# Tie-breaking rule in the build-time list scheduler that interleaves the pipeline streams

A Trainium2 kernel in raw Bass, reviewed for correctness before it was run.

## The reference

~~~python
import numpy as np
import jax
import jax.numpy as jnp
def _softmax(x, axis=-1):
    return jax.nn.softmax(x, axis=axis)
def _gelu(x):
    return jax.nn.gelu(x, approximate=True)
def _silu(x):
    return jax.nn.silu(x)
def _sigmoid(x):
    return jax.nn.sigmoid(x)
def _layernorm(x, axis=-1, eps=1e-05):
    m = jnp.mean(x, axis=axis, keepdims=True)
    v = jnp.var(x, axis=axis, keepdims=True)
    return (x - m) / jnp.sqrt(v + eps)
def _scatter_add(tgt, idx, src, axis=0):
    return tgt.at[idx].add(src)
def _segment_sum(src, seg, n):
    return jax.ops.segment_sum(src, seg, n)
kernel_name = 'mk_adaln_attn_ffn_d1_seqx_r4_3160bf'
def setup_inputs(seed: int=0):
    np.random.seed(seed)
    _w = jnp.asarray
    def _rec_inputs():
        import jax
        import jax.numpy as jnp
        _rk = jax.random.key(seed)
        x = -0.0003929 + 0.9999 * jax.random.normal(jax.random.fold_in(_rk, 1), (8, 512, 256), jnp.float32)
        _lenS = 512 - jax.random.randint(jax.random.fold_in(_rk, 7), (8,), 0, max(1, 512 // 4) + 1, jnp.int32)
        _lenS2 = 512 - jax.random.randint(jax.random.fold_in(_rk, 8), (8,), 0, max(1, 512 // 4) + 1, jnp.int32)
        itok_B_0_7 = jax.random.randint(jax.random.fold_in(_rk, 11), (8,), 0, 8, jnp.int32)
        condB_tauraws = -5.74692 + 0.777674 * jax.random.normal(jax.random.fold_in(_rk, 12), (8,), jnp.float32)
        cond_256 = -0.000235209 + 0.019331 * jax.random.normal(jax.random.fold_in(_rk, 13), (8, 64), jnp.float32)
        condB_bn2 = jnp.zeros((8,), jnp.float32)
        cond_1024 = -4.10585e-05 + 0.0199478 * jax.random.normal(jax.random.fold_in(_rk, 15), (8, 256), jnp.float32)
        return (x, itok_B_0_7, condB_tauraws, cond_256, condB_bn2, cond_1024)
    x, itok_B_0_7, condB_tauraws, cond_256, condB_bn2, cond_1024 = _rec_inputs()
    def _L0_cond_setup():
        import jax, jax.numpy as jnp
        import numpy as np
        S, O, H = (8, 256, 256)
        B, N = (32, 128)
        key = jax.random.key(seed)
        k1, k2, k3, k4 = jax.random.split(key, 4)
        x = jax.random.normal(k1, (B, N, H), dtype=jnp.float32)
        subject_id = jax.random.randint(k2, (B,), 0, S)
        wbound = jnp.sqrt(2.0 / 6.0) * jnp.sqrt(3.0 / H)
        weight = jax.random.uniform(k3, (S, O, H), minval=-wbound, maxval=wbound, dtype=jnp.float32)
        bbound = 1.0 / jnp.sqrt(H)
        bias = jax.random.uniform(k4, (S, O), minval=-bbound, maxval=bbound, dtype=jnp.float32)
        return {'x': x, 'subject_id': subject_id, 'weight': weight, 'bias': bias}
    _L0_cond_all = _L0_cond_setup()
    _L0_cond_in = {k: v for k, v in _L0_cond_all.items() if k in ('weight', 'bias')}
    del _L0_cond_all
    def _L0_attn_setup():
        import jax, jax.numpy as jnp
        import numpy as np
        EMBED_DIM = 256
        NUM_HEADS = 16
        HEAD_DIM = EMBED_DIM // NUM_HEADS
        BATCH = 2
        SEQ = 512
        BASE = 10000.0
        EPS = 1e-05
        def _lrpe(t, theta, offset=0):
            n = t.shape[-2]
            idx = (jnp.arange(n) + offset).reshape(1, -1, 1).astype(theta.dtype)
            ang = theta * idx
            return jnp.concatenate([t * jnp.cos(ang), t * jnp.sin(ang)], axis=-1)
        key = jax.random.key(seed)
        ks = jax.random.split(key, 8)
        d, h, hd = (EMBED_DIM, NUM_HEADS, HEAD_DIM)
        s = d ** (-0.5)
        x = jax.random.normal(ks[0], (BATCH, SEQ, d), dtype=jnp.float32)
        Wq = jax.random.normal(ks[1], (d, d), dtype=jnp.float32) * s
        Wk = jax.random.normal(ks[2], (d, d), dtype=jnp.float32) * s
        Wv = jax.random.normal(ks[3], (d, d), dtype=jnp.float32) * s
        Wo = jax.random.normal(ks[4], (d, d), dtype=jnp.float32) * s
        G1 = jax.random.normal(ks[5], (d, hd), dtype=jnp.float32) * s
        G2 = jax.random.normal(ks[6], (hd, d), dtype=jnp.float32) * hd ** (-0.5)
        gamma = jnp.ones((d,), jnp.float32)
        beta = jnp.zeros((d,), jnp.float32)
        theta = jnp.asarray((BASE ** (-2.0 / (h * hd) * np.arange(h * hd))).reshape(h, 1, hd), dtype=jnp.float32)
        return {'x': x, 'Wq': Wq, 'Wk': Wk, 'Wv': Wv, 'Wo': Wo, 'G1': G1, 'G2': G2, 'gamma': gamma, 'beta': beta, 'theta': theta}
    _L0_attn_all = _L0_attn_setup()
    _L0_attn_in = {k: v for k, v in _L0_attn_all.items() if k in ('Wq', 'Wk', 'Wv', 'Wo', 'G1', 'G2', 'gamma', 'beta', 'theta')}
    del _L0_attn_all
    def _L0_cond2_setup():
        import jax, jax.numpy as jnp
        import numpy as np
        import math
        B, T, E, D = (4, 512, 256, 4)
        def _tau_init(t):
            a = 0.1 ** (1.0 / max(t - 1, 1))
            tt = -math.log(max(a, 1e-10))
            return math.log(math.exp(tt) - 1 + 1e-10)
        def causal_ema(b, tau_raw):
            alpha = jnp.exp(-jax.nn.softplus(tau_raw)).astype(b.dtype)
            def step(h, bt):
                h = alpha * h + bt
                return (h, h)
            h0 = jnp.zeros((b.shape[0], b.shape[2]), b.dtype)
            _, hs = jax.lax.scan(step, h0, jnp.swapaxes(b, 0, 1))
            return jnp.swapaxes(hs, 0, 1)
        key = jax.random.key(seed)
        ks = jax.random.split(key, 10)
        s = 0.02
        return {'x': jax.random.normal(ks[0], (B, T, E), jnp.float32), 'tau_ctx': jnp.float32(_tau_init(max(T // 2, 4))), 'tau_raws': jnp.array([_tau_init(max(T // 2 ** i, 2)) for i in range(D)], jnp.float32), 'Wg': jax.random.normal(ks[1], (E, 2 * E), jnp.float32) * s, 'bg': jnp.full((E,), -0.5, jnp.float32), 'Wn1': jax.random.normal(ks[2], (E // 4, E), jnp.float32) * s, 'bn1': jnp.zeros((E // 4,), jnp.float32), 'Wn2': jax.random.normal(ks[3], (D, E // 4), jnp.float32) * s, 'bn2': jnp.zeros((D,), jnp.float32), 'blend': jax.random.normal(ks[4], (D, E), jnp.float32) * s, 'Wsoma': jax.random.normal(ks[5], (E, E), jnp.float32) * s, 'bsoma': jnp.zeros((E,), jnp.float32), 'Wtemp': jax.random.normal(ks[6], (E, E), jnp.float32) * s, 'btemp': jnp.zeros((E,), jnp.float32), 'Wout': jax.random.normal(ks[7], (E, E), jnp.float32) * s, 'gamma': jnp.ones((E,), jnp.float32), 'beta': jnp.zeros((E,), jnp.float32)}
    _L0_cond2_all = _L0_cond2_setup()
    _L0_cond2_in = {k: v for k, v in _L0_cond2_all.items() if k in ('tau_ctx', 'Wg', 'bg', 'Wn1', 'bn1', 'Wsoma', 'bsoma', 'Wtemp', 'btemp', 'Wout', 'gamma', 'beta')}
    del _L0_cond2_all
    def _L0_ffn_setup():
        import jax, jax.numpy as jnp
        import numpy as np
        HIDDEN = 256
        INNER = 1024
        def _weight_quant(w):
            scale = 1.0 / jnp.clip(jnp.mean(jnp.abs(w)), 1e-05)
            wq = jnp.clip(jnp.round(w * scale), -1.0, 1.0) / scale
            return w + jax.lax.stop_gradient(wq - w)
        def _act_quant(x):
            scale = 127.0 / jnp.clip(jnp.max(jnp.abs(x), axis=-1, keepdims=True), 1e-05)
            xq = jnp.clip(jnp.round(x * scale), -128.0, 127.0) / scale
            return x + jax.lax.stop_gradient(xq - x)
        def _bitlinear(x, w):
            return jnp.einsum('bsi,oi->bso', _act_quant(x), _weight_quant(w))
        key = jax.random.key(seed)
        k0, k1, k2, k3 = jax.random.split(key, 4)
        x = jax.random.normal(k0, (4, 512, HIDDEN), dtype=jnp.float32)
        w_gate = jax.random.normal(k1, (INNER, HIDDEN), dtype=jnp.float32) / np.sqrt(HIDDEN)
        w_up = jax.random.normal(k2, (INNER, HIDDEN), dtype=jnp.float32) / np.sqrt(HIDDEN)
        w_down = jax.random.normal(k3, (HIDDEN, INNER), dtype=jnp.float32) / np.sqrt(INNER)
        return {'x': x, 'w_gate': w_gate, 'w_up': w_up, 'w_down': w_down}
    _L0_ffn_all = _L0_ffn_setup()
    _L0_ffn_in = {k: v for k, v in _L0_ffn_all.items() if k in ('w_gate', 'w_up', 'w_down')}
    del _L0_ffn_all
    return {'x': x, 'itok_B_0_7': itok_B_0_7, 'condB_tauraws': condB_tauraws, 'cond_256': cond_256, 'condB_bn2': condB_bn2, 'cond_1024': cond_1024, 'L0_cond_weight': _L0_cond_in['weight'], 'L0_cond_bias': _L0_cond_in['bias'], 'L0_attn_Wq': _L0_attn_in['Wq'], 'L0_attn_Wk': _L0_attn_in['Wk'], 'L0_attn_Wv': _L0_attn_in['Wv'], 'L0_attn_Wo': _L0_attn_in['Wo'], 'L0_attn_G1': _L0_attn_in['G1'], 'L0_attn_G2': _L0_attn_in['G2'], 'L0_attn_gamma': _L0_attn_in['gamma'], 'L0_attn_beta': _L0_attn_in['beta'], 'L0_attn_theta': _L0_attn_in['theta'], 'L0_cond2_tau_ctx': _L0_cond2_in['tau_ctx'], 'L0_cond2_Wg': _L0_cond2_in['Wg'], 'L0_cond2_bg': _L0_cond2_in['bg'], 'L0_cond2_Wn1': _L0_cond2_in['Wn1'], 'L0_cond2_bn1': _L0_cond2_in['bn1'], 'L0_cond2_Wsoma': _L0_cond2_in['Wsoma'], 'L0_cond2_bsoma': _L0_cond2_in['bsoma'], 'L0_cond2_Wtemp': _L0_cond2_in['Wtemp'], 'L0_cond2_btemp': _L0_cond2_in['btemp'], 'L0_cond2_Wout': _L0_cond2_in['Wout'], 'L0_cond2_gamma': _L0_cond2_in['gamma'], 'L0_cond2_beta': _L0_cond2_in['beta'], 'L0_ffn_w_gate': _L0_ffn_in['w_gate'], 'L0_ffn_w_up': _L0_ffn_in['w_up'], 'L0_ffn_w_down': _L0_ffn_in['w_down']}
def reference(x, itok_B_0_7, condB_tauraws, cond_256, condB_bn2, cond_1024, L0_cond_weight, L0_cond_bias, L0_attn_Wq, L0_attn_Wk, L0_attn_Wv, L0_attn_Wo, L0_attn_G1, L0_attn_G2, L0_attn_gamma, L0_attn_beta, L0_attn_theta, L0_cond2_tau_ctx, L0_cond2_Wg, L0_cond2_bg, L0_cond2_Wn1, L0_cond2_bn1, L0_cond2_Wsoma, L0_cond2_bsoma, L0_cond2_Wtemp, L0_cond2_btemp, L0_cond2_Wout, L0_cond2_gamma, L0_cond2_beta, L0_ffn_w_gate, L0_ffn_w_up, L0_ffn_w_down):
    import jax
    import jax.numpy as jnp
    def _L0_cond_ref(x, subject_id, weight, bias):
        import jax, jax.numpy as jnp
        import numpy as np
        S, O, H = (8, 256, 256)
        B, N = (32, 128)
        W = weight[subject_id]
        b = bias[subject_id]
        y = jnp.einsum('bnh,boh->bno', x, W) + b[:, None, :]
        return y
    def _L0_attn_ref(x, Wq, Wk, Wv, Wo, G1, G2, gamma, beta, theta):
        import jax, jax.numpy as jnp
        import numpy as np
        EMBED_DIM = 256
        NUM_HEADS = 16
        HEAD_DIM = EMBED_DIM // NUM_HEADS
        BATCH = 2
        SEQ = 512
        BASE = 10000.0
        EPS = 1e-05
        def _lrpe(t, theta, offset=0):
            n = t.shape[-2]
            idx = (jnp.arange(n) + offset).reshape(1, -1, 1).astype(theta.dtype)
            ang = theta * idx
            return jnp.concatenate([t * jnp.cos(ang), t * jnp.sin(ang)], axis=-1)
        b, n, d = x.shape
        h, hd = (NUM_HEADS, HEAD_DIM)
        q = jax.nn.silu(x @ Wq)
        k = jax.nn.silu(x @ Wk)
        v = x @ Wv
        split = lambda t: t.reshape(b, n, h, hd).transpose(0, 2, 1, 3)
        q, k, v = (split(q), split(k), split(v))
        q = _lrpe(q, theta)
        k = _lrpe(k, theta)
        mask = jnp.tril(jnp.ones((n, n), dtype=x.dtype))
        energy = jnp.einsum('bhnd,bhmd->bhnm', q, k) * mask
        out = jnp.einsum('bhnm,bhmd->bhnd', energy, v)
        out = out.transpose(0, 2, 1, 3).reshape(b, n, d)
        out = out @ Wo
        gate = jax.nn.sigmoid(x @ G1 @ G2)
        out = out * gate
        mu = jnp.mean(out, axis=-1, keepdims=True)
        var = jnp.var(out, axis=-1, keepdims=True)
        out = (out - mu) / jnp.sqrt(var + EPS) * gamma + beta
        return out
    def _L0_cond2_ref(x, tau_ctx, tau_raws, Wg, bg, Wn1, bn1, Wn2, bn2, blend, Wsoma, bsoma, Wtemp, btemp, Wout, gamma, beta):
        import jax, jax.numpy as jnp
        import numpy as np
        import math
        B, T, E, D = (4, 512, 256, 4)
        def _tau_init(t):
            a = 0.1 ** (1.0 / max(t - 1, 1))
            tt = -math.log(max(a, 1e-10))
            return math.log(math.exp(tt) - 1 + 1e-10)
        def causal_ema(b, tau_raw):
            alpha = jnp.exp(-jax.nn.softplus(tau_raw)).astype(b.dtype)
            def step(h, bt):
                h = alpha * h + bt
                return (h, h)
            h0 = jnp.zeros((b.shape[0], b.shape[2]), b.dtype)
            _, hs = jax.lax.scan(step, h0, jnp.swapaxes(b, 0, 1))
            return jnp.swapaxes(hs, 0, 1)
        ctx = causal_ema(x, tau_ctx)
        gate_in = jnp.concatenate([x, ctx], axis=-1)
        wg = jax.nn.sigmoid(jnp.einsum('btc,ec->bte', gate_in, Wg) + bg)
        gated = x * wg
        h1 = jax.nn.gelu(jnp.einsum('btc,hc->bth', x, Wn1) + bn1, approximate=False)
        mod = 0.5 + jax.nn.sigmoid(jnp.einsum('bth,dh->btd', h1, Wn2) + bn2)
        traces = jax.vmap(lambda tau, m: causal_ema(gated * m[..., None], tau))(tau_raws, jnp.moveaxis(mod, -1, 0))
        blend_w = jax.nn.softmax(blend, axis=0)
        temporal = jnp.einsum('dbtc,dc->btc', traces, blend_w)
        gate = jax.nn.sigmoid(jnp.einsum('btc,ec->bte', temporal, Wtemp) + btemp)
        soma = jax.nn.gelu(jnp.einsum('btc,ec->bte', x, Wsoma) + bsoma, approximate=False)
        out = jnp.einsum('btc,ec->bte', soma * gate, Wout)
        mu = out.mean(-1, keepdims=True)
        var = out.var(-1, keepdims=True)
        return (out - mu) / jnp.sqrt(var + 1e-05) * gamma + beta
    def _L0_ffn_ref(x, w_gate, w_up, w_down):
        import jax, jax.numpy as jnp
        import numpy as np
        HIDDEN = 256
        INNER = 1024
        def _weight_quant(w):
            scale = 1.0 / jnp.clip(jnp.mean(jnp.abs(w)), 1e-05)
            wq = jnp.clip(jnp.round(w * scale), -1.0, 1.0) / scale
            return w + jax.lax.stop_gradient(wq - w)
        def _act_quant(x):
            scale = 127.0 / jnp.clip(jnp.max(jnp.abs(x), axis=-1, keepdims=True), 1e-05)
            xq = jnp.clip(jnp.round(x * scale), -128.0, 127.0) / scale
            return x + jax.lax.stop_gradient(xq - x)
        def _bitlinear(x, w):
            return jnp.einsum('bsi,oi->bso', _act_quant(x), _weight_quant(w))
        gate = jax.nn.silu(_bitlinear(x, w_gate))
        up = _bitlinear(x, w_up)
        return _bitlinear(gate * up, w_down)
    x = x + _L0_attn_ref(_L0_cond_ref(x, itok_B_0_7, L0_cond_weight, L0_cond_bias), L0_attn_Wq, L0_attn_Wk, L0_attn_Wv, L0_attn_Wo, L0_attn_G1, L0_attn_G2, L0_attn_gamma, L0_attn_beta, L0_attn_theta)
    x = x + _L0_ffn_ref(_L0_cond2_ref(x, L0_cond2_tau_ctx, condB_tauraws, L0_cond2_Wg, L0_cond2_bg, L0_cond2_Wn1, L0_cond2_bn1, cond_256, condB_bn2, cond_1024, L0_cond2_Wsoma, L0_cond2_bsoma, L0_cond2_Wtemp, L0_cond2_btemp, L0_cond2_Wout, L0_cond2_gamma, L0_cond2_beta), L0_ffn_w_gate, L0_ffn_w_up, L0_ffn_w_down)
    return x
_drawn_inputs = setup_inputs
def setup_inputs(seed=0):
    import zlib
    import numpy as np
    out = dict(_drawn_inputs(seed))
    spreads = {'condB_bn2': (0.0, 2.0),
     'L0_attn_gamma': (1.0, 0.2),
     'L0_attn_beta': (0.0, 0.1),
     'L0_cond2_bg': (-0.5, 0.6),
     'L0_cond2_bn1': (0.0, 2.0),
     'L0_cond2_bsoma': (0.0, 0.1),
     'L0_cond2_btemp': (0.0, 2.0),
     'L0_cond2_gamma': (1.0, 0.2),
     'L0_cond2_beta': (0.0, 0.468)}
    factors = {'condB_tauraws': 8.0, 'cond_256': 35.133, 'cond_1024': 64.0, 'L0_cond2_Wn1': 36.497}
    for name, (base, spread) in spreads.items():
        noise = np.random.default_rng([zlib.crc32(name.encode()), seed]).standard_normal(out[name].shape)
        drawn = base * np.exp(spread * noise) if base else spread * noise
        out[name] = jnp.asarray(drawn.astype(out[name].dtype))
    for name, factor in factors.items():
        out[name] = (out[name] * factor).astype(out[name].dtype)
    return out
~~~

## The kernel before

This version passed the check below.

Parts that the change does not touch are left out, as marked.

~~~python
import concourse.bass as bass
from concourse import mybir
from contextlib import ExitStack
import numpy as np
NB, NT, CH = 8, 512, 256
NJ = 4
P = 128
MAGIC = 12582912.0
WP = {}
_off = 0
for _n, _w in (("g1", 256), ("g2", 256), ("wo", 512), ("wg", 1024), ("wn1", 256), ("wsoma", 512), ("wtemp", 512),
               ("wout", 512), ("wn2", 8), ("bg", 2), ("bsoma", 2), ("btemp", 2), ("bn1", 1), ("taurow", 1)):
    WP[_n] = (_off, _off + _w)
    _off += _w
WPN = _off
BP = {}
_off = 0
for _n, _w in (("theta", 256), ("tau", 9), ("ga", 256), ("ba", 256), ("gc", 256), ("bc", 256), ("blend", 2048)):
    BP[_n] = (_off, _off + _w)
    _off += _w
BPN = _off
CP = {}
# ... lines 23 to 26 left out
CPN = _off
# ... lines 28 to 30 left out
class Queue:
# ... lines 32 to 43 left out
    def op(self, waits, *fns):
        if self.strict and self.count:
            self.wait(Tok(self.sem, self.count))
        self.wait(*waits)
        for f, cost in fns:
            self.clock += cost * self.rate
        for f, cost in fns[:-1]:
            self.items.append(f)
        self.count += 1
# ... lines 53 to 69 left out
def build(nc, x, xT, condW, ids, wpack, wqkv, bpack, cpack, ffnw, out):
    f32, bf16, i32 = mybir.dt.float32, mybir.dt.bfloat16, mybir.dt.int32
    ALU = mybir.AluOpType
    ACT = mybir.ActivationFunctionType
    AX = mybir.AxisListType.X
    ctx = ExitStack()
    with ctx:
        def sb(name, shape, dt=f32):
            return ctx.enter_context(nc.sbuf_tensor(name, shape, dt))
        def sem(name):
            return ctx.enter_context(nc.semaphore(name))
        W = sb("W", [P, WPN])
        B = sb("B", [P, BPN])
        C = sb("C", [P, CPN])
        PX = C[0:32, CP["pexp"][0]:CP["pexp"][1]].rearrange("p (j t) -> p j t", j=4)
        IDS = sb("IDS", [1, NB], i32)
        WQ = sb("WQ", [P, 2, 1024])
        CS = sb("CS", [P, NJ, 512])
        L = sb("L", [P, 8, P])
        UBL = sb("UBL", [32, CH])
        END = sb("END", [P, 8])
        LA = sb("LA", [P, 16])
        ALC = sb("ALC", [P, 1])
        ONES = sb("ONES", [P, P])
        EPS = sb("EPS", [P, 2])
        HB = sb("HB", [P, 6])
        FW = sb("FW", [P, 3, 2048], bf16)
        WS = sb("WS", [P, 8])
        X = sb("X", [P, NJ, CH])
        XT = sb("XT", [P, 2, NT])
        CW = sb("CW", [P, 514])
        YT = sb("YT", [P, 2, NT])
        TH = sb("TH", [P, 2, 512])
        TG = sb("TG", [P, 3, CH])
        V = sb("V", [P, 2, 512])
        SQK = TH
        QP = sb("QP", [P, 2, 512])
        KP = sb("KP", [P, 2, 512])
        QT = sb("QT", [P, 2, 512])
        KT = sb("KT", [P, 2, 512])
        EB = sb("EB", [P, 4, 4, P])
        SS = sb("SS", [P, 2, CH])
        OT = sb("OT", [P, 2, 2, P])
        OG = sb("OG", [P, 2, CH])
        ON = OG
        BN = sb("BN", [P, 2, 6])
        MV = sb("MV", [P, 2, 2])
        RS = sb("RS", [P, 2, 2])
        X1 = sb("X1", [P, 3, NJ, CH])
        X1T = sb("X1T", [P, 2, 2, NT])
        CT = sb("CT", [P, 2, NT])
        WGT = sb("WGT", [P, 2, NT])
        GT = WGT
        H1 = sb("H1", [65, NT])
        MT = sb("MT", [P, 32])
        MOD = sb("MOD", [P, 2, NJ, 8])
        AP_ = sb("AP_", [P, NJ, 32])
        G = sb("G", [P, 2, NJ, CH])
        UB = sb("UB", [32, 2, CH])
        GD = sb("GD", [P, 2, 4, CH])
        SC1 = GD[:, 0, :, :].rearrange("p a b -> p (a b)")
        TT = sb("TT", [P, 2, NT])
        SM = sb("SM", [P, 2, NT])
        TP = sb("TP", [P, 2, NT])
        SG = TP
# ... lines 135 to 137 left out
        ZN = sb("ZN", [P, 4, CH])
        ZG = ZN
        ZM = ZN
        AM = sb("AM", [P, 8, 4])
        ZQ = sb("ZQ", [P, 4, CH], bf16)
        FT = sb("FT", [P, 2, 4])
        FH = sb("FH", [P, 1024])
        FS = FH
        HP = sb("HP", [P, 2, 1024])
        STG = HP[:, :, :].rearrange("p a b -> p (a b)")
        HM = sb("HM", [P, 1024], bf16)
        IDB = sb("IDB", [P, P], bf16)
        HQ = sb("HQ", [P, 2, 1024], bf16)
        banks = [ctx.enter_context(nc.psum_tensor(f"ps{i}", [P, 512], f32)) for i in range(8)]
        ring = Ring([Bank(b) for b in banks[:6]])
        TB = Bank(banks[6])
        SB = Bank(banks[7])
# ... lines 155 to 159 left out
        T = {}
# ... lines 161 to 239 left out
        TWO_PI = 6.283185307179586
# ... lines 241 to 323 left out
        NC = NB * NJ
# ... lines 325 to 426 left out
                T["xb", c] = pool.op([T["x", b, j], t_b], tt(X[:, j, :], X[:, j, :], b_("ba"), ALU.add))
                yield [("ot", c), ("tg", c)] + N(("x1", c - 2))
                bk, fr = ring.take()
                T["wo", c] = t = pe.op([T["ot", c], t_w] + fr, *[mm(bk.ap[:, 0:256], OT[:, s, h, :], wo[:, h, :], h == 0, h == 1) for h in range(2)])
                T["og", c] = t = dve.op([t, T["tg", c]] + G_(("x1", c - 2)), stt(OG[:, s, :], TG[:, c % 3, :], 1.0, bk.ap[:, 0:256], ALU.add, ALU.mult))
                bk.free = [t]
                t = dve.op([t], bst(BN[:, s, :], OG[:, s, :]))
                t = dve.op([t] + G_(("on", c - 2)), bag(MV[:, s, :], BN[:, s, :]))
                t = pool.op([t, t_eps] + G_(("on", c - 2)), ts(RS[:, s, 0:1], MV[:, s, 1:2], EPS[:, 0:1], ALU.add))
                T["rs", c] = pool.op([t], tt(RS[:, s, 1:2], RS[:, s, 0:1], EPS[:, 1:2], ALU.pow))
                yield [("rs", c)] + N(("st", c - 12))
                T["on", c] = t = dve.op([T["rs", c]], ts(ON[:, s, :], OG[:, s, :], MV[:, s, 0:1], ALU.subtract, RS[:, s, 1:2], ALU.mult))
                t = pool.op([t, t_b], tt(ON[:, s, :], ON[:, s, :], b_("ga"), ALU.mult))
                T["x1", c] = t = pool.op([t, T["xb", c]] + G_(("st", c - 12)), tt(X1[:, b % 3, j, :], ON[:, s, :], X[:, j, :], ALU.add))
                if b + 1 < NB:
                    load_x(b + 1, j)
                yield [("x1", c)] + N(("gt", b - 2, 1), ("soma", b - 2, 1))
                bk, fr = ring.take()
                t = pe.op([t] + fr, *[tr(bk.ap[:, g * P:(g + 1) * P], X1[:, b % 3, j, g * P:(g + 1) * P]) for g in range(2)])
                T["x1t", c] = act.op([t] + G_(("gt", b - 2, 1), ("soma", b - 2, 1)),
                                     af(X1T[:, b % 2, :, cols], bk.ap[:, 0:256].rearrange("p (k n) -> p k n", k=2), ACT.Copy))
                bk.free = [T["x1t", c]]
        def stream_d():
            wn1 = w_("wn1").rearrange("p (k n) -> p k n", k=2)
            wg = w_("wg").rearrange("p (k n) -> p k n", k=4)
            wsoma = w_("wsoma").rearrange("p (k n) -> p k n", k=2)
            for b in range(NB):
                k = b % 2
                yield [("x1t", 4 * b + 3), "alc", "end"] + N(("wg", b - 1, 1), ("mod", b - 1))
                tx = T["x1t", 4 * b + 3]
                bk, fr = ring.take()
                t = pe.op([tx, t_w] + fr, *[mm(bk.ap[:, :], wn1[:, h, :], X1T[:, k, h, :], h == 0, h == 1) for h in range(2)])
                T["h1", b] = act.op([t, t_h1] + G_(("mod", b - 1)), af(H1[0:64, :], bk.ap[0:64, :], ACT.Gelu, bias=w_("bn1")[0:64, :]))
                bk.free = [T["h1", b]]
                for h in range(2):
                    T["ctx", b] = dve.op([tx, T["alc"]] + G_(("wg", b - 1, 1)), el(CT[:, h, :], lambda e, h=h, k=k: e.tensor_tensor_scan(
                        CT[:, h, :], ALC[:, 0:1].to_broadcast([P, NT]), X1T[:, k, h, :], 0.0, ALU.mult, ALU.add)))
                yield [("h1", b)] + N(("modv", b - 1), ("gd", 4 * (b - 2) + 3), ("u", b - 1))
                bk, fr = ring.take()
                T["mod", b] = t = pe.op([T["h1", b]] + fr, *[mm(bk.ap[:, j * 8:(j + 1) * 8], H1[0:65, j * P:(j + 1) * P], w_("wn2")[0:65, :]) for j in range(4)])
                t = act.op([t] + G_(("modv", b - 1)), af(MT[:, :], bk.ap[:, 0:32], ACT.Tanh, scale=0.5))
                bk.free = [t]
                T["modv", b] = tmod = dve.op([t] + G_(("gd", 4 * (b - 2) + 3), ("apd", b - 1)),
                                             ts(MOD[:, k, :, :], MT[:, :].rearrange("p (j d) -> p j d", j=4), 0.25, ALU.mult, 0.5, ALU.add))
                for j in range(NJ):
                    T["apd", b] = dve.op([tmod, T["end"], t_ap0] + G_(("u", b - 1)), tt(AP_[:, j, 8 * j:8 * j + 8], MOD[:, k, j, :], END[:, :], ALU.mult))
                for o in range(2):
                    yield [("ctx", b)] + N(("gtr", 4 * (b - 1) + 3))
                    bk, fr = ring.take()
                    T["wg", b, o] = t = pe.op([tx, T["ctx", b]] + fr,
                                              *[mm(bk.ap[:, :], wg[:, h, o * P:(o + 1) * P],
                                                   X1T[:, k, h, :] if h < 2 else CT[:, h - 2, :], h == 0, h == 3) for h in range(4)])
                    t = act.op([t, t_half] + G_(("gtr", 4 * (b - 1) + 3)), af(WGT[:, o, :], bk.ap[:, :], ACT.Tanh, bias=HB[:, o:o + 1], scale=0.5))
                    bk.free = [t]
                    T["gt", b, o] = dve.op([t], stt(GT[:, o, :], WGT[:, o, :], 1.0, X1T[:, k, o, :], ALU.add, ALU.mult))
                for o in range(2):
                    yield N(("sg", b - 1, 1))
                    bk, fr = ring.take()
                    T["soma", b, o] = t = pe.op([tx] + fr, *[mm(bk.ap[:, :], wsoma[:, h, o * P:(o + 1) * P], X1T[:, k, h, :], h == 0, h == 1) for h in range(2)])
                    T["sm", b, o] = act.op([t] + G_(("sg", b - 1, 1)), af(SM[:, o, :], bk.ap[:, :], ACT.Gelu, bias=w_("bsoma")[:, o:o + 1]))
                    bk.free = [T["sm", b, o]]
                for j in range(NJ):
                    yield [("gt", b, 1)] + N(("gd", 4 * (b - 2) + j), ("u", b - 2))
                    bk, fr = ring.take()
                    T["gtr", 4 * b + j] = t = pe.op([T["gt", b, 1]] + fr, *[tr(bk.ap[:, o * P:(o + 1) * P], GT[:, o, j * P:(j + 1) * P]) for o in range(2)])
                    T["g", 4 * b + j] = act.op([t] + G_(("gd", 4 * (b - 2) + j), ("u", b - 2)), af(G[:, k, j, :], bk.ap[:, 0:256], ACT.Copy))
                    bk.free = [T["g", 4 * b + j]]
                yield [("g", 4 * b + 3), ("apd", b), "ubl"] + N(("tmp", 4 * (b - 2) + 3))
                bk, fr = ring.take()
                T["u", b] = t = pe.op([T["apd", b]] + [T["g", 4 * b + j] for j in range(4)] + fr,
                                      *[mm(bk.ap[0:32, 0:256], AP_[:, j, :], G[:, k, j, :], j == 0, j == 3) for j in range(4)])
                T["ub", b] = dve.op([t, T["ubl"]] + G_(("tmp", 4 * (b - 2) + 3)), tt(UB[:, k, :], bk.ap[0:32, 0:256], UBL[:, :], ALU.mult))
                bk.free = [T["ub", b]]
        def stream_e():
            for c in range(NC):
                b, j = c // 4, c % 4
                k = b % 2
                bk = TB
                for q in range(2):
                    if q == 0:
                        yield [("g", c), ("modv", b), "bl"] + N(("tmpq", c - 1, q))
                    else:
                        yield N(("tmpq", c - 1, q), ("temp", b - 1, 1))
                    for d in range(4):
                        t = dve.op([T["g", c], T["modv", b], T["bl"]] + G_(("tmpq", c - 1, q)),
                                   stt(GD[:, q, d, :], bl[:, 4 * q + d, :], MOD[:, k, j, 4 * q + d:4 * q + d + 1], G[:, k, j, :], ALU.mult, ALU.mult))
                    T["gd", c] = T["gdq", c, q] = t
                    yield [("gdq", c, q)] + ([("ub", b)] if q else [])
                    fns = []
                    for o in range(2):
                        oc = slice(o * P, (o + 1) * P)
                        for d in range(4):
                            fns.append(mm(bk.ap[:, oc], GD[:, q, d, oc], L[:, 4 * q + d, :], q == 0 and o == 0 and d == 0, False))
                        if j and q:
                            fns.append(mm(bk.ap[:, oc], UB[0:8 * j, k, oc], PX[0:8 * j, j, :], False, False))
                    T["tmpq", c, q] = pe.op([T["gd", c], T["L"], T["px"]] + ([T["ub", b]] if q else bk.free), *fns)
                T["tmp", c] = T["tmpq", c, 1]
                T["tt", c] = act.op([T["tmp", c]] + G_(("temp", b - 1, 1)),
                                    af(TT[:, :, j * P:(j + 1) * P], bk.ap[:, 0:256].rearrange("p (k n) -> p k n", k=2), ACT.Copy))
                bk.free = [T["tt", c]]
        def stream_f():
            wtemp = w_("wtemp").rearrange("p (k n) -> p k n", k=2)
            wout = w_("wout").rearrange("p (k n) -> p k n", k=2)
            for b in range(NB):
                for o in range(2):
                    yield [("tt", 4 * b + 3), ("sm", b, o)] + N(("wout", 4 * (b - 1) + 3))
                    bk, fr = ring.take()
                    T["temp", b, o] = t = pe.op([T["tt", 4 * b + 3]] + fr, *[mm(bk.ap[:, :], wtemp[:, h, o * P:(o + 1) * P], TT[:, h, :], h == 0, h == 1) for h in range(2)])
                    t = act.op([t, t_half] + G_(("wout", 4 * (b - 1) + 3)), af(TP[:, o, :], bk.ap[:, :], ACT.Tanh, bias=HB[:, 4 + o:5 + o], scale=0.5))
                    bk.free = [t]
                    T["sg", b, o] = dve.op([t, T["sm", b, o]], stt(SG[:, o, :], TP[:, o, :], 1.0, SM[:, o, :], ALU.add, ALU.mult))
                for j in range(NJ):
                    c = 4 * b + j
                    s = c % 4
                    yield [("sg", b, 1)] + N(("ztr", c - 4))
                    bk, fr = ring.take()
                    T["wout", c] = t = pe.op([T["sg", b, 1]] + fr, *[mm(bk.ap[:, 0:256], SG[:, h, j * P:(j + 1) * P], wout[:, h, :], h == 0, h == 1) for h in range(2)])
                    T["zc", c] = act.op([t] + G_(("ztr", c - 4)), af(ZN[:, s, :], bk.ap[:, 0:256], ACT.Copy))
                    bk.free = [T["zc", c]]
                    t = dve.op([T["zc", c]], bst(BN2[:, s, :], ZN[:, s, :]))
                    t = dve.op([t] + G_(("zn", c - 4)), bag(MV2[:, s, :], BN2[:, s, :]))
                    t = pool.op([t, t_eps] + G_(("zn", c - 4)), ts(RS2[:, s, 0:1], MV2[:, s, 1:2], EPS[:, 0:1], ALU.add))
                    T["rs2", c] = pool.op([t], tt(RS2[:, s, 1:2], RS2[:, s, 0:1], EPS[:, 1:2], ALU.pow))
        def stream_g():
            for c in range(NC):
                s, a = c % 4, c % 8
                yield [("rs2", c), ("zc", c)] + N(("fin", c - 8))
                T["zn", c] = t = dve.op([T["zc", c], T["rs2", c]], ts(ZN[:, s, :], ZN[:, s, :], MV2[:, s, 0:1], ALU.subtract, RS2[:, s, 1:2], ALU.mult))
                t = dve.op([t], tt(ZG[:, s, :], ZN[:, s, :], b_("gc"), ALU.mult))
                t = dve.op([t], tt(ZG[:, s, :], ZG[:, s, :], b_("bc"), ALU.add))
                t = dve.op([t] + G_(("fin", c - 8)), red_(AM[:, a, 0:1], ZG[:, s, :], ALU.max, True))
                t = dve.op([t], ts(AM[:, a, 1:2], AM[:, a, 0:1], 1e-5, ALU.max, 1.0 / 127, ALU.mult))
                t = dve.op([t], rec(AM[:, a, 2:3], AM[:, a, 1:2]))
                T["zm", c] = t = dve.op([t], ts(ZM[:, s, :], ZG[:, s, :], AM[:, a, 2:3], ALU.mult, MAGIC, ALU.add))
        def stream_g2():
            for c in range(NC):
                s = c % 4
                yield [("zm", c)] + N(("gu", c - 4))
                bk, fr = ring.take()
                T["ztr", c] = t = pe.op([T["zm", c]] + fr, *[tr(bk.ap[:, g * P:(g + 1) * P], ZM[:, s, g * P:(g + 1) * P]) for g in range(2)])
                T["zq", c] = act.op([t] + G_(("gu", c - 4)), af(ZQ[:, c % 4, :], bk.ap[:, 0:256], ACT.Copy, bias=-MAGIC))
                bk.free = [T["zq", c]]
        def stream_h():
            wgt = FW[:, 0, :].rearrange("p (k n) -> p k n", k=2)
            wup = FW[:, 1, :].rearrange("p (k n) -> p k n", k=2)
            for c in range(NC):
                s, a = c % 2, c % 8
                for n in range(2):
                    nc_ = slice(n * 512, (n + 1) * 512)
                    yield [("zq", c), ("ws", 3), ("fw", 2)] + N(("fin", c - 2), ("hm", c - 2), ("hp", c - 1, n))
                    if n == 0:
                        tf0 = dve.op([T["zm", c], T["ws", 3]] + G_(("fin", c - 2)), tt(FT[:, s, 0:1], AM[:, a, 1:2], WS[:, 7:8], ALU.mult))
                        tf = dve.op([], stt(AM[:, a, 3:4], AM[:, a, 1:2], AM[:, a, 1:2], WS[:, 6:7], ALU.mult, ALU.mult))
                    b1, f1 = ring.take()
                    b2, f2 = ring.take()
                    t = pe.op([T["zq", c], T["fw", 0], T["fw", 1]] + f1 + f2,
                              *[mm(bk.ap[:, :], ZQ[:, c % 4, h * P:(h + 1) * P], w[:, h, nc_], h == 0, h == 1)
                                for bk, w in ((b1, wgt), (b2, wup)) for h in range(2)])
                    T["gu", c] = t
                    t = act.op([t, tf0] + G_(("hp", c - 1, n)), af(FH[:, nc_], b1.ap[:, :], ACT.Tanh, scale=FT[:, s, 0:1]))
                    t = dve.op([t], stt(FS[:, nc_], FH[:, nc_], 1.0, b1.ap[:, :], ALU.add, ALU.mult))
                    b1.free = [t]
                    T["hp", c, n] = t = dve.op([t, T["fw", 2]] + G_(("hm", c - 2)), tt(HP[:, s, nc_], FS[:, nc_], b2.ap[:, :], ALU.mult))
                    b2.free = [t]
                yield [("hp", c, 1)] + N(("htr", c - 1))
                t = dve.op([t], red_(FT[:, s, 1:2], HP[:, s, :], ALU.max, True))
                t = dve.op([t, tf], ts(FT[:, s, 1:2], FT[:, s, 1:2], AM[:, a, 3:4], ALU.mult, 1e-5, ALU.max))
                t = dve.op([t], rec(FT[:, s, 2:3], FT[:, s, 1:2]))
                t = dve.op([t], ts(FT[:, s, 2:3], FT[:, s, 2:3], AM[:, a, 3:4], ALU.mult, 127.0, ALU.mult))
                T["fq", c] = dve.op([T["ws", 2], t], ts(FT[:, s, 3:4], FT[:, s, 1:2], WS[:, 2:3], ALU.mult, 1.0 / 127, ALU.mult))
                t = pool.op([t], ts(HP[:, s, :], HP[:, s, :], FT[:, s, 2:3], ALU.mult, MAGIC, ALU.add))
                T["hm", c] = pool.op([t] + G_(("htr", c - 1)), ts(HM[:, :], HP[:, s, :], -MAGIC, ALU.add, 1.0, ALU.mult))
        def stream_i():
            wdn = FW[:, 2, :].rearrange("p (k n) -> p k n", k=8)
            for c in range(NC):
                b, j, s = c // 4, c % 4, c % 2
                yield [("hm", c)] + N(("dn", c - 2))
                for n in range(2):
                    bk, fr = ring.take()
                    T["htr", c] = t2 = pe.op([T["hm", c]] + fr, *[trb(half(bk)[:, g * P:(g + 1) * P], HM[:, n * 512 + g * P:n * 512 + (g + 1) * P]) for g in range(4)])
                    T["hq", c] = th = act.op([t2] + G_(("dn", c - 2)), af(HQ[:, s, n * 512:(n + 1) * 512], half(bk)[:, 0:512], ACT.Copy))
                    bk.free = [th]
                yield [("hq", c)]
                bk, fr = ring.take()
                T["dn", c] = t = pe.op([T["hq", c], T["fw", 2]] + fr, *[mm(bk.ap[:, 0:256], HQ[:, s, i * P:(i + 1) * P], wdn[:, i, :], i == 0, i == 7) for i in range(8)])
                T["fin", c] = t = dve.op([t, T["fq", c]] + [T["x1t", c]], stt(X1[:, b % 3, j, :], bk.ap[:, 0:256], FT[:, s, 3:4], X1[:, b % 3, j, :], ALU.mult, ALU.add))
                bk.free = [t]
                T["st", c] = sp.dma([t], s_o[c % 12], 16 * (c // 12 + 1), lambda e, b=b, j=j: e.dma_start(out[b, j], X1[:, b % 3, j, :]))
        def stream_w():
            yield from ffn_weights()
        streams = [[g(), None] for g in (stream_i, stream_h, stream_g2, stream_g, stream_f, stream_e, stream_d, stream_c, stream_b, stream_a, stream_w, stream_tables)]
        for g in streams:
            g[1] = next(g[0])
        while streams:
            best = None
            for n, g in enumerate(streams):
                if g[1] is not None and any(k not in T for k in g[1]):
                    continue
                ready = max([T[k].at for k in g[1] or []], default=0.0)
                start = max(ready, pe.clock)
                cost = (start, n)
                if best is None or cost < best[0]:
                    best = (cost, g)
            assert best is not None, [g[1] for g in streams]
            g = best[1]
            try:
                g[1] = next(g[0])
            except StopIteration:
                streams.remove(g)
        sp.wait(*[T["st", c] for c in range(20, 32)])
        act.wait(Tok(s_u, 64))
        block = ctx.enter_context(nc.Block())
        @block.sync
        def _(e):
            for f in sp.items:
                f(e)
        @block.gpsimd
        def _(e):
            for f in pool.items:
                f(e)
        @block.vector
        def _(e):
            for f in dve.items:
                f(e)
        @block.scalar
        def _(e):
            for f in act.items:
                f(e)
        @block.tensor
        def _(e):
            for f in pe.items:
                f(e)
def _cols(a, k):
    a = np.asarray(a)
    return np.ascontiguousarray(a.reshape(k, P, -1).transpose(1, 0, 2).reshape(P, -1))
def _pad(a):
    a = np.asarray(a)
    o = np.zeros((P, a.shape[1]), a.dtype)
    o[:a.shape[0]] = a
    return o
def _wide(a):
    o = np.zeros((a.shape[0], P), a.dtype)
    o[:, :a.shape[1]] = a
    return o
def _constants():
    p, f = np.arange(P)[:, None], np.arange(P)[None, :]
    pe = np.zeros((P, NJ, P), np.float32)
    for r in range(32):
        for J in range(NJ):
            pe[r, J] = np.maximum(128 * (J - r // 8 - 1) + np.arange(P) + 1, 0)
    parts = {
        "ident": np.eye(P), "mask": (f >= p) * 1.0, "diff": np.maximum(f - p, 0),
        "smask": (p // 32 == (np.arange(256)[None, :] % 64) // 16) * 1.0,
        "ncol": p + 128 * np.arange(4)[None, :], "tail": 127 - p, "pexp": pe.reshape(P, 512),
    }
    return np.concatenate([np.asarray(parts[n], np.float32) for n in CP], axis=1)
def kernel(**inputs):
    import concourse.bacc as _bacc
    from concourse import mybir as _mybir
    from concourse.bass_utils import run_bass_kernel_spmd as _run
    a = {n: np.asarray(v) for n, v in inputs.items()}
    x = a["x"]
    cwt = a["L0_cond_weight"].transpose(0, 2, 1).reshape(8, 2, P, 256).transpose(0, 2, 1, 3).reshape(8, P, 512)
    cwb = a["L0_cond_bias"].reshape(8, 2, P).transpose(0, 2, 1)
    wp = {
        "wo": _cols(a["L0_attn_Wo"], 2), "wg": _cols(a["L0_cond2_Wg"].T, 4), "wn1": _cols(_wide(a["L0_cond2_Wn1"].T), 2),
        "wsoma": _cols(a["L0_cond2_Wsoma"].T, 2), "wtemp": _cols(a["L0_cond2_Wtemp"].T, 2),
        "wout": _cols(a["L0_cond2_Wout"].T, 2), "g1": _pad(a["L0_attn_G1"].T), "g2": _pad(a["L0_attn_G2"]),
        "wn2": _pad(np.concatenate([a["cond_256"].T, a["condB_bn2"][None, :]], axis=0)),
        "bg": _cols(a["L0_cond2_bg"][:, None], 2), "bsoma": _cols(a["L0_cond2_bsoma"][:, None], 2),
        "btemp": _cols(a["L0_cond2_btemp"][:, None], 2), "bn1": _pad(a["L0_cond2_bn1"][:, None]),
        "taurow": _pad(np.tile(a["condB_tauraws"], 4)[:, None]),
    }
    bp = {"theta": a["L0_attn_theta"], "tau": np.concatenate([a["condB_tauraws"], a["L0_cond2_tau_ctx"].reshape(1)]),
          "ga": a["L0_attn_gamma"], "ba": a["L0_attn_beta"], "gc": a["L0_cond2_gamma"], "bc": a["L0_cond2_beta"],
          "blend": a["cond_1024"]}
    arrays = {
        "x": x.reshape(8, 4, P, 256).transpose(0, 2, 1, 3),
        "xT": x.transpose(0, 2, 1).reshape(8, 2, P, 512).transpose(0, 2, 1, 3),
        "condW": np.concatenate([cwt, cwb], axis=2),
        "ids": a["itok_B_0_7"].reshape(1, 8),
        "wpack": np.concatenate([wp[n] for n in WP], axis=1),
        "wqkv": np.concatenate([a["L0_attn_Wq"], a["L0_attn_Wk"], a["L0_attn_Wv"]], axis=1).reshape(2, P, 768).transpose(1, 0, 2),
        "bpack": np.concatenate([bp[n].reshape(-1) for n in BP]),
        "cpack": _constants(),
        "ffnw": np.stack([_cols(a["L0_ffn_w_gate"].T, 2), _cols(a["L0_ffn_w_up"].T, 2), _cols(a["L0_ffn_w_down"].T, 8)]),
    }
    arrays = {n: np.ascontiguousarray(v) for n, v in arrays.items()}
    nc = _bacc.Bacc("TRN2", target_bir_lowering=False, num_devices=1)
    args = [nc.dram_tensor(n, v.shape, _mybir.dt.from_np(v.dtype), kind="ExternalInput").ap() for n, v in arrays.items()]
    o = nc.dram_tensor("out", (8, 4, P, 256), _mybir.dt.float32, kind="ExternalOutput").ap()
    build(nc, *args, o)
    r = _run(nc, [arrays], core_ids=[0])
    return np.asarray(r.results[0]["out"]).reshape(8, 512, 256)
~~~

## The change

The kernel is written as twelve generator streams, and a build-time scheduler picks the next step by earliest estimated start on the tensor engine. This version changes the choice among steps with equal start, so the stream later in the list, which is the one further upstream, goes first. The aim is to let table setup, weight preparation and the attention stages run ahead and fill the buffers between stages. The dependency keys and tokens in each stream are meant to keep any emission order correct.

~~~diff
--- before.py
+++ after.py
@@ -623,9 +623,9 @@
                 if g[1] is not None and any(k not in T for k in g[1]):
                     continue
                 ready = max([T[k].at for k in g[1] or []], default=0.0)
                 start = max(ready, pe.clock)
-                cost = (start, n)
+                cost = (start, -n)
                 if best is None or cost < best[0]:
                     best = (cost, g)
             assert best is not None, [g[1] for g in streams]
             g = best[1]
~~~

## The check

The check is the build for the chip, then a run in the instruction-level simulator with its race detector on. The run must end, and the outputs must be finite and agree with the reference within bounds. The ways it can end:

A. it passes
B. a data race: two accesses to the same memory (SBUF, PSUM or DRAM) that nothing orders, a PSUM bank conflict among them
C. a semaphore race: a wait that different increments can meet, or an increment or clear that is not ordered with a wait and can change what the wait sees
D. deadlock or hang: instructions wait on each other for ever, whether the build finds the cycle, the simulator stops, or the run times out
E. NaN or inf turns up in an output or on the way
F. wrong values: finite, but they differ from the reference by more than the check allows
G. a read of memory that was never written or still holds another tile's data, or an access out of bounds
H. the build refuses the kernel: no space, an operand or instruction that the hardware rules do not allow, or a check of the builder such as low-precision accumulation
I. the chip stops the program with an error

## The review, before the run

**What moves.** `start = max(ready, pe.clock)`, so every step already ready before `pe.clock` ties. Previously `stream_i` and `stream_h` won ties. Now tables, weights, a, b, c, d, e, f, g and g2 all go ahead of h. The emission order changes on every engine, and correctness rests on each `yield` key and `G_` token being exact.

**Build or run deadlock.** Keys are only added to `T`, so an enabled stream stays enabled. Every wait names a token already emitted. The order cannot create a cycle, and the `assert best is not None` that held before should hold again. `T["L"]` and `T["px"]` are read without being yielded themselves, but `stream_e` yields `"bl"`, which the tables stream sets after both.

**Checked and safe.**
- `X1`: `("st", c - 12)` is both yielded and waited on; `st` follows `fin`, which waits on `x1t`.
- `X1T`: `gt(b-2,1)` and `soma(b-2,1)` cover the PE and DVE readers.
- `GT`, `SM`, `TP`, `TT`, `UB` and `AP_`: each has its last reader as a yielded guard.
- `HP`, `HM`, `HQ`, `FT` and `FH`: guarded by `hm(c-2)`, `htr(c-1)`, `dn(c-2)`, `fin(c-2)` and `hp(c-1,n)`. `htr` is assigned twice, but with no yield between.
- Ring banks: in the visible streams each take and its `free` fall in one step. `TB` belongs to `stream_e` alone.
- Output semaphores: `s_o[c % 12]` has one transfer in flight, because `x1(c)` waits on `st(c-12)`.

**Key published twice, first case.** `T["gd", c] = T["gdq", c, q] = t` exists after q=0, while q=1 still has to read `G` and `MOD`. This is closed elsewhere. Before `mod(b)`, stream d has emitted `soma(b-1)`, which needs `sg(b-2,1)`, which needs `tt(4(b-2)+3)`. That last key comes after q=1.

**Key published twice, second case.** In `stream_h`, `T["gu", c] = t` sits inside `for n in range(2)`, with a yield at the top of each n. After n=0 the key exists, although the n=1 matmuls still have to read `ZQ[:, c % 4, ...]`. `stream_g2` uses this key to free the slot: `N(("gu", c - 4))`, then `act.op([t] + G_(("gu", c - 4)), af(ZQ[:, c % 4, :], ...))`.

Take h at chunk 0 and g2 at chunk 4, both on slot 0:
1. PE: the n=0 matmuls for chunk 0, which publish `gu(0)`.
2. g2 is now enabled and wins a tie with h. PE: transposes `ztr(4)`. ACT: `zq(4)` waits for `ztr(4)` and the n=0 token, then overwrites `ZQ[:, 0, :]`.
3. PE: the n=1 matmuls for chunk 0 wait on `T["zq", 0]`, weights and ring frees, but not on `zq(4)`.

Nothing orders the ACT write against the PE read. The two banks n=1 takes are unlikely to be the one `zq(4)` just freed, so `f1` and `f2` should not supply the order by accident. The Trainium skill's architecture page says engines are independent streams ordered only by semaphores.

No other guard keeps g2 away. `zm(c)` needs only `fin(c-8)`, `wout(c)` needs `ztr(c-4)`, and `x1` may run 12 chunks past the store. So g2 can wait exactly at `gu(c-4)`, and upstream-first order tends to fill the pipeline to that point.

Under the old rule h beat g2 on ties, so n=1 normally followed n=0 directly. Now any ready upstream stream may step in between, pushing `pe.clock` up until g2 ties as well. Over 28 reuses of `ZQ`, one such interleaving is likely. The least trusted place is the `gu` guard on `ZQ`.

If ring frees happened to order the accesses, the result would be wrong values. If h always kept pace, the kernel would pass.

Chances: A 17%, B 69%, C 1%, D 3%, E 1%, F 6%, G 1%, H 2%, I 0%.
Forecast: B

## The result

The version failed with a data race.

~~~text
RaceCondition: Single-core race (core 0)
WRITE(ZQ) without proper synchronization with prior op READ(ZQ) which is PE instruction #2506, but this WRITE is only synchronized with PE instructions through #2503.
Prior Instruction I-9359 :  PE Matmult out=[dt.float32@ps3_set:[[512, 128], [1, 512]]] in=[dt.bfloat16@FW_set+2560:[[6144, 128], [1, 512]], dt.bfloat16@ZQ_set+512:[[1024, 128], [1, 128]]] start_tensor_calc=True stop_tensor_calc=False tile_size=(128, 128) tile_position=(0, 0) 
Current Instruction I-5797 : ACT Activation wait:S[s_pe]>=457 out=[dt.bfloat16@ZQ_set+512:[[1024, 128], [1, 256]]] in=[dt.float32@ps4_set:[[512, 128], [1, 256]], -12582912, 1, 0] func=ActivationFunctionType.Copy  update:S[s_act]++1
~~~

## The repair

A later version passed the same check. Against the failing version:

~~~diff
--- before.py
+++ after.py
@@ -504,28 +504,30 @@
                 bk = TB
                 for q in range(2):
                     if q == 0:
                         yield [("g", c), ("modv", b), "bl"] + N(("tmpq", c - 1, q))
                     else:
                         yield N(("tmpq", c - 1, q), ("temp", b - 1, 1))
                     for d in range(4):
                         t = dve.op([T["g", c], T["modv", b], T["bl"]] + G_(("tmpq", c - 1, q)),
                                    stt(GD[:, q, d, :], bl[:, 4 * q + d, :], MOD[:, k, j, 4 * q + d:4 * q + d + 1], G[:, k, j, :], ALU.mult, ALU.mult))
-                    T["gd", c] = T["gdq", c, q] = t
+                    T["gdq", c, q] = t
+                    if q == 1:
+                        T["gd", c] = t
                     yield [("gdq", c, q)] + ([("ub", b)] if q else [])
                     fns = []
                     for o in range(2):
                         oc = slice(o * P, (o + 1) * P)
                         for d in range(4):
                             fns.append(mm(bk.ap[:, oc], GD[:, q, d, oc], L[:, 4 * q + d, :], q == 0 and o == 0 and d == 0, False))
                         if j and q:
                             fns.append(mm(bk.ap[:, oc], UB[0:8 * j, k, oc], PX[0:8 * j, j, :], False, False))
-                    T["tmpq", c, q] = pe.op([T["gd", c], T["L"], T["px"]] + ([T["ub", b]] if q else bk.free), *fns)
+                    T["tmpq", c, q] = pe.op([T["gdq", c, q], T["L"], T["px"]] + ([T["ub", b]] if q else bk.free), *fns)
                 T["tmp", c] = T["tmpq", c, 1]
                 T["tt", c] = act.op([T["tmp", c]] + G_(("temp", b - 1, 1)),
                                     af(TT[:, :, j * P:(j + 1) * P], bk.ap[:, 0:256].rearrange("p (k n) -> p k n", k=2), ACT.Copy))
                 bk.free = [T["tt", c]]
         def stream_f():
             wtemp = w_("wtemp").rearrange("p (k n) -> p k n", k=2)
             wout = w_("wout").rearrange("p (k n) -> p k n", k=2)
             for b in range(NB):
                 for o in range(2):
@@ -576,19 +578,20 @@
                     yield [("zq", c), ("ws", 3), ("fw", 2)] + N(("fin", c - 2), ("hm", c - 2), ("hp", c - 1, n))
                     if n == 0:
                         tf0 = dve.op([T["zm", c], T["ws", 3]] + G_(("fin", c - 2)), tt(FT[:, s, 0:1], AM[:, a, 1:2], WS[:, 7:8], ALU.mult))
                         tf = dve.op([], stt(AM[:, a, 3:4], AM[:, a, 1:2], AM[:, a, 1:2], WS[:, 6:7], ALU.mult, ALU.mult))
                     b1, f1 = ring.take()
                     b2, f2 = ring.take()
                     t = pe.op([T["zq", c], T["fw", 0], T["fw", 1]] + f1 + f2,
                               *[mm(bk.ap[:, :], ZQ[:, c % 4, h * P:(h + 1) * P], w[:, h, nc_], h == 0, h == 1)
                                 for bk, w in ((b1, wgt), (b2, wup)) for h in range(2)])
-                    T["gu", c] = t
+                    if n == 1:
+                        T["gu", c] = t
                     t = act.op([t, tf0] + G_(("hp", c - 1, n)), af(FH[:, nc_], b1.ap[:, :], ACT.Tanh, scale=FT[:, s, 0:1]))
                     t = dve.op([t], stt(FS[:, nc_], FH[:, nc_], 1.0, b1.ap[:, :], ALU.add, ALU.mult))
                     b1.free = [t]
                     T["hp", c, n] = t = dve.op([t, T["fw", 2]] + G_(("hm", c - 2)), tt(HP[:, s, nc_], FS[:, nc_], b2.ap[:, :], ALU.mult))
                     b2.free = [t]
                 yield [("hp", c, 1)] + N(("htr", c - 1))
                 t = dve.op([t], red_(FT[:, s, 1:2], HP[:, s, :], ALU.max, True))
                 t = dve.op([t, tf], ts(FT[:, s, 1:2], FT[:, s, 1:2], AM[:, a, 3:4], ALU.mult, 1e-5, ALU.max))
                 t = dve.op([t], rec(FT[:, s, 2:3], FT[:, s, 1:2]))
@@ -618,19 +621,19 @@
         for g in streams:
             g[1] = next(g[0])
         while streams:
             best = None
             for n, g in enumerate(streams):
                 if g[1] is not None and any(k not in T for k in g[1]):
                     continue
                 ready = max([T[k].at for k in g[1] or []], default=0.0)
                 start = max(ready, pe.clock)
-                cost = (start, -n)
+                cost = (start, n)
                 if best is None or cost < best[0]:
                     best = (cost, g)
             assert best is not None, [g[1] for g in streams]
             g = best[1]
             try:
                 g[1] = next(g[0])
             except StopIteration:
                 streams.remove(g)
         sp.wait(*[T["st", c] for c in range(20, 32)])
~~~

## Which parts matter

Each of these was run through the same check:

- only the part of the repair at lines 522 to 522 (from `T["tmpq", c, q] = pe.op([T["gd", c], T["L"], T["px"]] + ([T["ub", b]] `) of the failing version: failed with a data race, as before
- only the part of the repair at lines 585 to 585 (from `T["gu", c] = t`) of the failing version: passed the check
- only the part of the repair at lines 627 to 627 (from `cost = (start, -n)`) of the failing version: passed the check

## Why

**The lines.** In `stream_h` the assignment `T["gu", c] = t` sits inside `for n in range(2)`, and each pass begins with a `yield`. The key therefore exists after the n=0 matmuls, while the n=1 matmuls, which read the same `ZQ[:, c % 4, ...]`, are not yet emitted.

`stream_g2` treats that key as "slot free". It yields `N(("gu", c - 4))` and then emits `act.op([t] + G_(("gu", c - 4)), af(ZQ[:, c % 4, :], ...))`. If it is resumed between the two passes, its ACT write gets the n=0 token and its own `ztr` token, both earlier on PE than the n=1 matmuls. The n=1 matmuls wait on `T["zq", c]`, the weights and the ring frees, none of which makes the later write wait for them.

**What the changed line did.** `cost = (start, -n)` makes the stream later in the list win a tie. Under `(start, n)`, only `stream_i` beat `stream_h` on a tie, so n=1 followed n=0 directly whenever its keys were ready by `pe.clock` and `stream_i` did not tie. With `-n`, `stream_g2` beats `stream_h` on a tie, and so do all the upstream streams. In the newly emitted order the write relied on the early key. The change did not create that key.

**The message, decoded.**
- The read is `FW_set+2560` by `ZQ_set+512`. Each `FW` plane has 2048 elements, and 2560 = 2048 + 512. That is `wup`, h=0, columns 512 to 1023: the n=1 pass.
- `ZQ_set+512` is 2 × 256, so the slot is `c % 4 == 2`. The 128 columns are the h=0 half.
- The write is ACT, `ZQ_set+512`, 256 wide, `Copy` with -12582912: the `zq` op of `stream_g2` on the same slot.
- The write is ordered after PE only through #2503, and the read is #2506. In the pass's order (gate h0, gate h1, up h0, up h1) the read is third. If the numbers run consecutively there, the pass starts at #2504 and the write is ordered after none of it.

The message does not give the chunk number, only its remainder of 2.

**What the repair does.** Publishing under `if n == 1: T["gu", c] = t` is the cure. `stream_g2` can no longer be resumed before the last read is emitted, and `G_` returns the n=1 token. Run alone, with `-n` still in place, this part passed.

Restoring `cost = (start, n)` also passed alone. The program emitted in that order has no reported race. The early key stays in the generator, however, so another change of costs or order could expose it again. This removes the symptom and leaves the cause.

The line `T["tmpq", c, q] = pe.op([T["gdq", c, q], ...` alone failed as before. It changes nothing: at that point `T["gd", c]` and `T["gdq", c, q]` hold the same token.

Delaying `T["gd", c]` until q=1 follows the same sound rule, but it was not run by itself. The pass with only the `gu` line shows that it is not needed in this order.

**Not settled.** `Ring`, `Tok`, `N` and `G_` are left out, so the exact ties that led to the interleaving cannot be replayed. The tool stopped at the race, so whether that run's values were wrong is not shown.

## On a chip

Yes, it could do harm: the ACT write can replace a chunk's quantised activations before the n=1 matmuls have read them, which would give wrong gate and up sums, and nothing in the code would report it. This rests on the code's missing wait and on the Trainium skill's architecture overview, which says engines run independently and that unsynchronised access to the same memory is a real hazard. No chip run is shown, and the tool message names the read as the prior access and the write as the current one, so whether the timing would go wrong on a chip is open.

## The review in hindsight

The review was right on both cause and letter. The deciding step was to ask of each shared key whether it is published before the last reader is emitted: "After n=0 the key exists, although the n=1 matmuls still have to read `ZQ[:, c % 4, ...]`." It then looked for another guard and found none, and judged it unlikely that ring frees would supply the order.

It also separated the two look-alike cases. It closed the early `gd` key through the chain `soma`, `sg`, `tt`, and the run with only the `gu` line repaired agrees, since it passed with the early `gd` key still there.

Its worked example used chunks 0 and 4 on slot 0. The tool reported slot 2, by the same mechanism. That the new order would actually reach the interleaving was an estimate, since the scheduler's helpers are left out.

## What to carry to other kernels

When a change alters only the order in which a build-time scheduler emits steps, check every "slot free" key for early publication: a key set again on each trip of a loop that also yields can exist before the last reader is emitted. Publish it only on the trip that emits the last use, and check that its token also covers any readers on other engines. A pass under one order shows that the check found no fault in one emitted program, not that the keys are right; here the old tie-break passed with the early key still in place. Where two keys look alike, look for another guard before calling either a fault.
